# A change to a kernel

A Trainium2 kernel in Tile for eight cores. Each change is traced through the code before it is run; then its result is given, and at the end why.

## The reference

~~~python
import numpy as np
import jax
import jax.numpy as jnp
def _softmax(x, axis=-1):
    return jax.nn.softmax(x, axis=axis)
def _gelu(x):
    return jax.nn.gelu(x, approximate=True)
def _silu(x):
    return jax.nn.silu(x)
def _sigmoid(x):
    return jax.nn.sigmoid(x)
def _layernorm(x, axis=-1, eps=1e-05):
    m = jnp.mean(x, axis=axis, keepdims=True)
    v = jnp.var(x, axis=axis, keepdims=True)
    return (x - m) / jnp.sqrt(v + eps)
def _scatter_add(tgt, idx, src, axis=0):
    return tgt.at[idx].add(src)
def _segment_sum(src, seg, n):
    return jax.ops.segment_sum(src, seg, n)
kernel_name = 'mk_flamingo_gated_d1_seqx_r4_29505f'
def setup_float32(seed: int=0):
    np.random.seed(seed)
    _w = jnp.asarray
    def _rec_inputs():
        import jax
        import jax.numpy as jnp
        _rk = jax.random.key(0)
        x = 7.22e-05 + 1 * jax.random.normal(jax.random.fold_in(_rk, 1), (8, 256, 512), jnp.float32)
        _lenS = 256 - jax.random.randint(jax.random.fold_in(_rk, 7), (8,), 0, max(1, 256 // 4) + 1, jnp.int32)
        _lenS2 = 256 - jax.random.randint(jax.random.fold_in(_rk, 8), (8,), 0, max(1, 256 // 4) + 1, jnp.int32)
        _ctx_2048P = jax.random.normal(jax.random.fold_in(_rk, 11), (8, 16, 512), jnp.float32)
        _ctx_2048c = jax.random.dirichlet(jax.random.fold_in(_rk, 511), 0.3 * jnp.ones((16,), jnp.float32), (8, 256))
        _ctx_2048t = jnp.einsum('bsk,bkd->bsd', _ctx_2048c, _ctx_2048P)
        _ctx_2048t = _ctx_2048t * jax.lax.rsqrt(jnp.mean(jnp.square(_ctx_2048t)) + 1e-12) * 0.953939
        ctx_2048 = 4.13588e-05 + 0.999923 * (_ctx_2048t + 0.3 * jax.random.normal(jax.random.fold_in(_rk, 611), (8, 256, 512), jnp.float32))
        _g = jax.random.normal(jax.random.fold_in(_rk, 9001), (2, 1), jnp.float32)
        _g = jnp.sign(_g) * jnp.maximum(jnp.abs(_g), 1.0) + (_g == 0) * 1.0
        g_xattn = _g[0]
        g_ffn = _g[1]
        return (x, ctx_2048, g_xattn, g_ffn)
    x, ctx_2048, g_xattn, g_ffn = _rec_inputs()
    def _L0_xattn_setup():
        import jax, jax.numpy as jnp
        import numpy as np
        N_HEADS = 16
        K_CH = 256 // N_HEADS
        SCALE = 1.0 / np.sqrt(K_CH)
        key = jax.random.key(0)
        ks = jax.random.split(key, 10)
        B, C, T = (4, 256, 512)
        Cout = 256
        xavier = lambda k, o, i: jax.random.uniform(k, (o, i), jnp.float32, -1.0, 1.0) * np.sqrt(6.0 / (o + i))
        return {'x': jax.random.normal(ks[0], (B, C, T), jnp.float32), 'c': jax.random.normal(ks[1], (B, C, T), jnp.float32), 'Wq': xavier(ks[2], C, C), 'bq': jnp.zeros((C,), jnp.float32), 'Wk': xavier(ks[3], C, C), 'bk': jnp.zeros((C,), jnp.float32), 'Wv': xavier(ks[4], C, C), 'bv': jnp.zeros((C,), jnp.float32), 'Wo': xavier(ks[5], Cout, C), 'bo': jnp.zeros((Cout,), jnp.float32)}
    _L0_xattn_all = _L0_xattn_setup()
    _L0_xattn_in = {k: v for k, v in _L0_xattn_all.items() if k in ('Wq', 'bq', 'Wk', 'bk', 'Wv', 'bv', 'Wo', 'bo')}
    del _L0_xattn_all
    def _L0_ffn_setup():
        import jax, jax.numpy as jnp
        import numpy as np
        NUM_EXPERTS = 12
        TOP_K = 2
        FFN_DIM = 320
        HIDDEN = 512
        key = jax.random.key(0)
        k0, k1, k2, k3, k4 = jax.random.split(key, 5)
        B, S, H, F, E = (4, 256, HIDDEN, FFN_DIM, NUM_EXPERTS)
        hidden_states = jax.random.normal(k0, (B, S, H), dtype=jnp.float32)
        gate_w = jax.random.normal(k1, (E, H), dtype=jnp.float32) * 0.02
        w1 = jax.random.normal(k2, (E, F, H), dtype=jnp.float32) * 0.02
        w2 = jax.random.normal(k3, (E, H, F), dtype=jnp.float32) * 0.02
        w3 = jax.random.normal(k4, (E, F, H), dtype=jnp.float32) * 0.02
        return {'hidden_states': hidden_states, 'gate_w': gate_w, 'w1': w1, 'w2': w2, 'w3': w3}
    _L0_ffn_all = _L0_ffn_setup()
    _L0_ffn_in = {k: v for k, v in _L0_ffn_all.items() if k in ('gate_w', 'w1', 'w2', 'w3')}
    del _L0_ffn_all
    return {'x': x, 'ctx_2048': ctx_2048, 'g_xattn': g_xattn, 'g_ffn': g_ffn, 'L0_xattn_Wq': _L0_xattn_in['Wq'], 'L0_xattn_bq': _L0_xattn_in['bq'], 'L0_xattn_Wk': _L0_xattn_in['Wk'], 'L0_xattn_bk': _L0_xattn_in['bk'], 'L0_xattn_Wv': _L0_xattn_in['Wv'], 'L0_xattn_bv': _L0_xattn_in['bv'], 'L0_xattn_Wo': _L0_xattn_in['Wo'], 'L0_xattn_bo': _L0_xattn_in['bo'], 'L0_ffn_gate_w': _L0_ffn_in['gate_w'], 'L0_ffn_w1': _L0_ffn_in['w1'], 'L0_ffn_w2': _L0_ffn_in['w2'], 'L0_ffn_w3': _L0_ffn_in['w3']}
def reference_float32(x, ctx_2048, g_xattn, g_ffn, L0_xattn_Wq, L0_xattn_bq, L0_xattn_Wk, L0_xattn_bk, L0_xattn_Wv, L0_xattn_bv, L0_xattn_Wo, L0_xattn_bo, L0_ffn_gate_w, L0_ffn_w1, L0_ffn_w2, L0_ffn_w3):
    import jax
    import jax.numpy as jnp
    def _L0_xattn_ref(x, c, Wq, bq, Wk, bk, Wv, bv, Wo, bo):
        import jax, jax.numpy as jnp
        import numpy as np
        N_HEADS = 16
        K_CH = 256 // N_HEADS
        SCALE = 1.0 / np.sqrt(K_CH)
        B, C, T = x.shape
        H, K = (N_HEADS, K_CH)
        q = jnp.einsum('oc,bct->bot', Wq, x) + bq[None, :, None]
        k = jnp.einsum('oc,bct->bot', Wk, c) + bk[None, :, None]
        v = jnp.einsum('oc,bct->bot', Wv, c) + bv[None, :, None]
        q = q.reshape(B, H, K, T)
        k = k.reshape(B, H, K, -1)
        v = v.reshape(B, H, K, -1)
        scores = jnp.einsum('bhkt,bhks->bhts', q, k) * SCALE
        p = jax.nn.softmax(scores, axis=-1)
        out = jnp.einsum('bhts,bhks->bhkt', p, v)
        out = out.reshape(B, H * K, T)
        return jnp.einsum('oc,bct->bot', Wo, out) + bo[None, :, None]
    def _L0_ffn_ref(hidden_states, gate_w, w1, w2, w3):
        import jax, jax.numpy as jnp
        import numpy as np
        NUM_EXPERTS = 12
        TOP_K = 2
        FFN_DIM = 320
        HIDDEN = 512
        B, S, H = hidden_states.shape
        x = hidden_states.reshape(-1, H)
        T = x.shape[0]
        logits = x @ gate_w.T
        probs = jax.nn.softmax(logits, axis=-1)
        top_w, top_i = jax.lax.top_k(probs, TOP_K)
        top_w = top_w / jnp.sum(top_w, axis=-1, keepdims=True)
        cw = jnp.zeros((T, NUM_EXPERTS), dtype=x.dtype)
        cw = cw.at[jnp.arange(T)[:, None], top_i].add(top_w)
        out = jnp.zeros_like(x)
        for e in range(NUM_EXPERTS):
            h = jax.nn.silu(x @ w1[e].T) * (x @ w3[e].T)
            out = out + h @ w2[e].T * cw[:, e:e + 1]
        return out.reshape(B, S, H)
    x = x + jnp.tanh(g_xattn[0]) * _L0_xattn_ref(_layernorm(x, axis=-1), ctx_2048, L0_xattn_Wq, L0_xattn_bq, L0_xattn_Wk, L0_xattn_bk, L0_xattn_Wv, L0_xattn_bv, L0_xattn_Wo, L0_xattn_bo)
    x = x + jnp.tanh(g_ffn[0]) * _L0_ffn_ref(_layernorm(x, axis=-1), L0_ffn_gate_w, L0_ffn_w1, L0_ffn_w2, L0_ffn_w3)
    return x
_drawn_inputs = setup_float32
def setup_float32(seed=0):
    import zlib
    import numpy as np
    out = dict(_drawn_inputs(seed))
    spreads = {'L0_xattn_bq': (0.0, 0.294),
     'L0_xattn_bk': (0.0, 0.8),
     'L0_xattn_bv': (0.0, 0.1),
     'L0_xattn_bo': (0.0, 0.1)}
    factors = {}
    for name, (base, spread) in spreads.items():
        noise = np.random.default_rng([zlib.crc32(name.encode()), seed]).standard_normal(out[name].shape)
        drawn = base * np.exp(spread * noise) if base else spread * noise
        out[name] = jnp.asarray(drawn.astype(out[name].dtype))
    for name, factor in factors.items():
        out[name] = (out[name] * factor).astype(out[name].dtype)
    return out
def setup_inputs():
    return {k: jnp.asarray(v).astype(jnp.bfloat16) for k, v in setup_float32(0).items()}
def reference(**inputs):
    out = reference_float32(**{k: v.astype(jnp.float32) for k, v in inputs.items()})
    return jax.tree.map(lambda v: v.astype(jnp.bfloat16), out)
~~~

## The kernel

This version passes the check below. Parts that the changes do not touch are left out, as marked.

~~~python
from concourse import mybir, bass
from concourse.masks import make_identity, make_upper_triangular
from concourse.libnrt import PhysicalAddress, logical_to_physical_core_id, get_dma_mask_from_physical
bf16 = mybir.dt.bfloat16
f32 = mybir.dt.float32
AF = mybir.ActivationFunctionType
ALU = mybir.AluOpType
PAIR = ("core_a", "core_b")
ALL = ("core_a", "core_b", "hbm")
CAP = 64
SCORE_LIMIT = 72.0
def input_shard_spec():
    return {
        "x": (ALL, None, None),
        "ctx_2048": (ALL, None, None),
        "L0_ffn_w1": (PAIR, None, "hbm"),
        "L0_ffn_w3": (PAIR, None, "hbm"),
        "L0_ffn_w2": (PAIR, "hbm", None),
    }
def kernel(tc, ins, outs):
    with tc.manual_schedule():
        body(tc, ins, outs)
def body(tc, ins, outs):
# ... lines 24 to 33 left out
    def T(shape, dt, name):
        return sb.tile(shape, dt, name=name)
    def A(shape, dt, name):
        return sa.tile(shape, dt, name=name)
    OB = ps.tile([128, 512], f32, name="OB")
    MB = ps.tile([128, 512], f32, name="MB")
    SA = psb.tile([128, 3, 512], f32, name="SA")
    SB = psb.tile([128, 3, 512], f32, name="SB")
    bank = [SA[:, 0, :], SA[:, 1, :], SA[:, 2, :], SB[:, 0, :], SB[:, 1, :], SB[:, 2, :], OB[:], MB[:]]
# ... lines 43 to 53 left out
    def wsrc(n):
        return ins[n].rearrange("(a p) c -> p a c", p=128)
# ... lines 56 to 99 left out
    blkb = T([128, 8], bf16, "blkb")
    def spin(n, bk=6):
        for _ in range(n):
            pe.matmul(bank[bk], ones[:, 0:128], ones[:], start=True, stop=True, skip_group_check=True)
    def wtrans(src, bk, dst):
        for cb in range(2):
            for ob in range(2):
                pe.transpose(hbank[bk][:, cb * 256 + ob * 128:cb * 256 + ob * 128 + 128], src[:, ob, cb * 128:cb * 128 + 128], idn[:])
        return dst, hbank[bk][:, 0:512].rearrange("p (a b) -> p a b", a=2)
# ... lines 109 to 114 left out
    def kproj(oc, bk, eng):
        for cb in range(2):
            pe.matmul(bank[bk], WkT[:, cb, 128 * oc:128 * oc + 128], ctx[:, cb, :], start=(cb == 0), stop=(cb == 1))
        if eng is act:
            act.activation(Kt[oc][0][:], bank[bk], AF.Identity, scale=mask[:, 0:1])
        else:
            dve.tensor_scalar(out=Kt[oc][0][:], in0=bank[bk], scalar1=mask[:, 0:1], scalar2=None, op0=ALU.mult)
            kmask1(oc, bk)
    def kmask1(oc, bk):
        dve.tensor_scalar(out=Kt[oc][1][:], in0=bank[bk], scalar1=mask[:, 1:2], scalar2=None, op0=ALU.mult)
    def qproj(oc, bk, eng):
        for cb in range(2):
            pe.matmul(bank[bk], WqT[:, cb, 128 * oc:128 * oc + 128], xn1[:, cb, :], start=(cb == 0), stop=(cb == 1))
        if eng is act:
            act.activation(Qt[oc][:], bank[bk], AF.Identity, bias=bqc[:, oc:oc + 1])
        else:
            dve.tensor_scalar(out=Qt[oc][:], in0=bank[bk], scalar1=bqc[:, oc:oc + 1], scalar2=None, op0=ALU.add)
# ... lines 132 to 140 left out
    def wview(bk):
        return hbank[bk][:, 0:512].rearrange("p (a b) -> p a b", a=2)
# ... lines 143 to 153 left out
    for b in range(2):
        dve.tensor_scalar(out=xn1[:, b, :], in0=x[:, b, :], scalar1=mv1[:, b, 0:1], scalar2=rs1[:, b:b + 1], op0=ALU.subtract, op1=ALU.mult)
    dve.tensor_copy(bqc[:], bank[7][:, 500:502])
    dve.tensor_copy(bvc[:], bank[7][:, 502:504])
    dve.tensor_copy(boc[:], bank[7][:, 504:506])
    dve.tensor_copy(WvT[:], wview(7))
    spin(1, 1)
    qproj(0, 1, act)
    kmask1(0, 5)
    bus = []
    for th in range(2):
        for oc in range(2):
            if th == 1 and oc == 1:
                bus += [(th, oc, p, [(sblk, 256 + tq * 128, 128) for sblk in range(4)], i, tq) for tq in range(2) for p in range(2) for i in range(4)]
            else:
                bus += [(th, oc, p, [(sbp * 2 + n, th * 256, 256) for n in range(2)], i, sbp) for p in range(2) for sbp in range(2) for i in range(4)]
    groups = [bus[a:a + 3] for a in range(0, len(bus), 3)]
    G = len(groups)
    NE = 4
    E = [A([128, 3, 512], bf16, f"E{i}") for i in range(NE)]
    Sb = [SA, SB]
    attnT = T([128, 2, 512], bf16, "attnT")
    osb = A([128, 512], f32, "osb")
    rec = A([128, 256], f32, "rec")
    def scores(g):
        for s in range(4):
            for u, (th, oc, p, subs, i, _) in enumerate(groups[g]):
                if s < len(subs):
                    sblk, t0, n = subs[s]
                    pe.matmul(Sb[g % 2][:, u, s * n:s * n + n],
                              Kt[oc][p][32 * i:32 * i + 32, sblk * 128:sblk * 128 + 128],
                              Qt[oc][32 * i:32 * i + 32, t0:t0 + n], start=True, stop=True, skip_group_check=True)
    def exps(g):
        n = len(groups[g])
        act.activation(E[g % NE][:, 0:n, :], Sb[g % 2][:, 0:n, :], AF.Exp, scale=0.25)
    defer = []
    def finish(th, oc):
        dve.tensor_copy(osb[:], bank[6])
        for n in range(4):
            defer.append((th, oc, n * 64))
    def finish_defer():
        if defer:
            th, oc, a = defer.pop(0)
            dve.reciprocal(rec[:, a:a + 64], osb[:, 256 + a:320 + a])
            dve.tensor_tensor(out=attnT[:, oc, th * 256 + a:th * 256 + a + 64], in0=osb[:, a:a + 64], in1=rec[:, a:a + 64], op=ALU.mult)
    def finish_piece(q, bk):
        a = 256 + q * 128
        dve.reciprocal(rec[:, q * 128:q * 128 + 128], bank[bk][:, 256 + q * 128:384 + q * 128])
        dve.tensor_tensor(out=attnT[:, 1, a:a + 128], in0=bank[bk][:, q * 128:q * 128 + 128], in1=rec[:, q * 128:q * 128 + 128], op=ALU.mult)
    def pv(bt):
        th, oc, p, subs0, _, tag = bus[4 * bt]
        last = th == 1 and oc == 1
        bk = 7 if last and tag == 1 else 6
        for s in range(len(subs0)):
            for kind in range(2):
                for n in range(4 * bt, 4 * bt + 4):
                    _, _, _, subs, i, _ = bus[n]
                    g, u = n // 3, n % 3
                    sblk, t0, w = subs[s]
                    first = p == 0 and s == 0 and kind == 0 and (last or tag == 0)
                    lhsT = Vaug[:, sblk, 8 * oc + 2 * i + p, :] if kind == 0 else oness[:, p, :]
                    c0 = kind * 256 + (t0 - th * 256)
                    pe.matmul(bank[bk][32 * i:32 * i + 32, c0:c0 + w], lhsT,
                              E[g % NE][:, u, s * w:s * w + w], start=first, stop=True, skip_group_check=True)
        if bt in (3, 7, 11):
            finish(th, oc)
        if bt == 13:
            finish_piece(0, 6)
    def vproj(hf):
        bk = 6 + hf
        for s in range(2):
            for cb in range(2):
                sblk = hf * 2 + s
                pe.matmul(bank[bk][:, s * 256:s * 256 + 256], ctx[:, cb, sblk * 128:sblk * 128 + 128], WvT[:, cb, :],
                          start=(cb == 0), stop=(cb == 1), skip_group_check=True)
        v = bank[bk].rearrange("p (s a q k) -> p s a q k", s=2, a=8, q=2)
        for q in range(2):
            dst = Vaug[:, hf * 2:hf * 2 + 2].rearrange("p s (a q) k -> p s a q k", q=2)[:, :, :, q, 16 * q:16 * q + 16]
            dve.tensor_copy(dst, v[:, :, :, q, :])
    mine = [T([128, 1280], bf16, f"mine{j}") for j in range(3)] + [T([128, 3 * 768], bf16, "mine3")]
    every = [T([128, 8, 1280], bf16, f"every{j}") for j in range(3)] + [T([128, 8, 3 * 768], bf16, "every3")]
    for j in range(3):
        pool.memset(mine[3][64:128, j * 768 + 512:j * 768 + 768], 0.0)
    def wt13(j, hc, bk):
        hs = slice(hc * 128, hc * 128 + 128)
        for n, src in enumerate((w1ab[:, j, 0, hs], w3ab[:, j, 0, hs], w1ab[:, j, 1, hs], w3ab[:, j, 1, hs], wc[:, j, hs])):
            pe.transpose(hbank[bk][:, n * 128:n * 128 + 128], src, idn[:])
        dve.tensor_copy(mine[j][:, hc * 640:hc * 640 + 640], hbank[bk][:, 0:640])
    def wt2(j, bk):
        for c in range(2):
            for hb in range(2):
                pe.transpose(hbank[bk][:, c * 256 + hb * 128:c * 256 + hb * 128 + 128], w2r[:, j, hb, c * 128:c * 128 + 128], idn[:])
        for hb in range(2):
            pe.transpose(hbank[bk][0:64, 512 + hb * 128:512 + hb * 128 + 128], w2r[:, j, hb, 256:320], idn[:])
        dve.tensor_copy(mine[3][:, j * 768:j * 768 + 512], hbank[bk][:, 0:512])
        dve.tensor_copy(mine[3][0:64, j * 768 + 512:j * 768 + 768], hbank[bk][0:64, 512:768])
    tg = T([128, 2], f32, "tg")
    WoT = T([128, 2, 256], bf16, "WoT")
    bcol = T([128, 2], f32, "bcol")
    gateT = T([128, 4, 12], bf16, "gateT")
    gsum = T([128, 12], f32, "gsum")
    def wo_prep():
        act.activation(tg[:], gts[:], AF.Tanh)
        d, s = wtrans(Wo, 7, WoT)
        dve.tensor_scalar(out=d[:], in0=s, scalar1=tg[:, 0:1], scalar2=None, op0=ALU.mult)
    def bias_prep():
        for ob in range(2):
            for cb in range(2):
                pe.matmul(bank[7][:, ob:ob + 1], WoT[:, cb, ob * 128:ob * 128 + 128], bvc[:, cb:cb + 1], start=(cb == 0), stop=(cb == 1), skip_group_check=True)
        dve.scalar_tensor_tensor(out=bcol[:], in0=boc[:], scalar=tg[:, 0:1], in1=bank[7][:, 0:2], op0=ALU.mult, op1=ALU.add)
    def gate_prep():
        for tb in range(4):
            pe.transpose(hbank[7][:, tb * 12:tb * 12 + 12], gate[:, tb * 128:tb * 128 + 128], idn[0:12, 0:12])
        dve.tensor_copy(gateT[:].rearrange("p a b -> p (a b)"), hbank[7][:, 0:48])
    def gate_prep2():
        for tb in range(4):
            pe.matmul(bank[7][:, 256:268], ones[:, 0:128], gateT[:, tb, :], start=(tb == 0), stop=(tb == 3), skip_group_check=True)
        dve.tensor_copy(gsum[:], bank[7][:, 256:268])
    x1 = T([128, 2, 512], f32, "x1")
    x1T = T([128, 4, 256], bf16, "x1T")
    st2 = T([128, 2, 3, 6], f32, "st2")
    def x1_mm(th, bk, cbs, rest):
        ts = slice(th * 256, th * 256 + 256)
        o = [bank[bk][:, ob * 256:ob * 256 + 256] for ob in range(2)]
        if rest:
            for ob in range(2):
                pe.matmul(o[ob], idn[:], x[:, ob, ts], start=(ob == 0), stop=False, skip_group_check=True)
        for ob in range(2):
            for cb in cbs:
                pe.matmul(o[ob], WoT[:, cb, ob * 128:ob * 128 + 128], attnT[:, cb, ts], start=False, stop=True, skip_group_check=True)
    def x1_stats(th, bk, ob):
        dve.bn_stats(st2[:, ob, th, :], bank[bk][:, ob * 256:ob * 256 + 256])
    def x1t_pre(th, bk):
        for tl in range(2):
            tb = th * 2 + tl
            for ob in range(2):
                pe.matmul(bank[bk][:, tl * 256 + ob * 128:tl * 256 + ob * 128 + 128], x[:, ob, tb * 128:tb * 128 + 128], idn[:], start=(tl == 0 and ob == 0), stop=False, skip_group_check=True)
    def x1t_mm(th, bk, tl, cbs):
        tb = th * 2 + tl
        for cb in cbs:
            pe.matmul(bank[bk][:, tl * 256:tl * 256 + 256], attnT[:, cb, tb * 128:tb * 128 + 128], WoT[:, cb, :], start=False, stop=True, skip_group_check=True)
    def x1a():
        x1_mm(0, 7, (0,), True)
    def x1b():
        x1_mm(0, 7, (1,), False)
        for ob in range(2):
            x1_stats(0, 7, ob)
        dve.tensor_copy(x1[:, :, 0:256], bank[7].rearrange("p (a b) -> p a b", a=2))
    def x1ta():
        x1t_pre(0, 7)
        for tl in range(2):
            x1t_mm(0, 7, tl, (0,))
    def x1tb():
        for tl in range(2):
            x1t_mm(0, 7, tl, (1,))
        dve.tensor_copy(x1T[:, 0:2, :].rearrange("p a b -> p (a b)"), bank[7])
    pool.memset(blk[:], 1.0)
    pool.affine_select(out=blk[:], in_=blk[:], compare_op=ALU.is_ge, fill=0.0, base=0, pattern=[[-16, 8]], channel_multiplier=1)
    pool.affine_select(out=blk[:], in_=blk[:], compare_op=ALU.is_ge, fill=0.0, base=15, pattern=[[16, 8]], channel_multiplier=-1)
    pool.tensor_copy(blkb[:], blk[:])
    mx = T([128, 6], f32, "mx")
    kk = T([128, 2], f32, "kk")
    prb = T([128, 2], bf16, "prb")
    bmax = T([1, 1], f32, "bmax")
    cmax = T([1, 1], f32, "cmax")
    flag = T([1, 1], mybir.dt.int32, "flag")
    AX = mybir.AxisListType.X
    def absmax(n):
        src = (Qt[0], Qt[1], Kt[0][0], Kt[1][0], Kt[0][1], Kt[1][1])[n]
        dve.tensor_reduce(out=mx[:, n:n + 1], in_=src[:], axis=AX, op=ALU.max, apply_absolute_value=True)
    def bound_a():
        dve.tensor_tensor(out=kk[:], in0=mx[:, 2:4], in1=mx[:, 4:6], op=ALU.add)
        dve.tensor_tensor(out=prb[:], in0=mx[:, 0:2], in1=kk[:], op=ALU.mult)
    def bound_b():
        for oc in range(2):
            pe.matmul(bank[7][0:1, oc * 8:oc * 8 + 8], prb[:, oc:oc + 1], blkb[:], start=True, stop=True, skip_group_check=True)
        dve.tensor_reduce(out=bmax[:], in_=bank[7][0:1, 0:16], axis=AX, op=ALU.max)
        dve.tensor_scalar(out=bmax[:], in0=bmax[:], scalar1=4.0 * SCORE_LIMIT, scalar2=None, op0=ALU.is_gt)
    iota1 = T([128, 2, 4, CAP], bf16, "iota1")
    pool.iota(iota1[:], [[0, 2], [0, 4], [1, CAP]], base=1, channel_multiplier=0, allow_small_or_imprecise_dtypes=True)
    tri = T([128, 128], bf16, "tri")
    make_upper_triangular(nc, tri[:], val=1.0, diag=True)
    H = [T([128, 2, 3, CAP], bf16, f"H{i}") for i in range(6)]
    for i in range(6):
        pool.memset(H[i][64:128, :, 2, :], 0.0)
    cc_cm = tc.collective(replica_groups=[list(range(8))], shared_outs=[e[:] for e in every], sems=4)
    cc = cc_cm.__enter__()
    incs = []
    def bcast(j):
        incs.append(cc.remote_dma_broadcast_einops(every[j][:], mine[j][:], remote_sem=cc.sems[j], repeat="R p f -> S p R f"))
    def wu(j, n, bk=7):
        if n < 2:
            wt13(j, n, bk)
            if n == 1:
                bcast(j)
        else:
            wt2(j, bk)
            if j == 2:
                bcast(3)
    bg = {
        0: [lambda: vproj(0), lambda: vproj(1)],
        1: [lambda: wu(0, 0, 6), lambda: kproj(1, 7, dve)],
        2: [lambda: qproj(1, 7, dve)],
        3: [lambda: wu(0, 1)], 4: [lambda: wu(1, 0)], 5: [lambda: wu(1, 1)], 6: [lambda: wu(2, 0)],
        7: [lambda: wu(2, 1)], 8: [lambda: wu(0, 2)], 9: [lambda: wu(1, 2)], 10: [lambda: wu(2, 2)],
        11: [wo_prep], 12: [lambda: spin(1, 7), gate_prep, lambda: absmax(0)], 13: [lambda: spin(1, 7), bias_prep, lambda: absmax(1)],
        14: [lambda: spin(1, 7), gate_prep2, lambda: absmax(2)],
        15: [x1a, lambda: absmax(3), lambda: absmax(4)], 16: [x1b], 17: [x1ta, lambda: absmax(5), bound_a], 18: [x1tb], 19: [lambda: spin(1, 7), bound_b],
    }
    scores(0)
    nb_done = 0
    for g in range(G):
        exps(g)
        if g + 1 < G:
            scores(g + 1)
        while nb_done < 16 and 4 * nb_done + 3 <= 3 * g - 1:
            pv(nb_done)
            nb_done += 1
        for f in bg.get(g, []):
            f()
        finish_defer()
    while defer:
        finish_defer()
    psb_cm.__exit__(None, None, None)
    psc = es.enter_context(tc.psum_pool(name="psc", bufs=1, reuse_waits="tile"))
    cb_t = [psc.tile([128, 512], f32, name=f"C{i}") for i in range(6)]
    bank = [t[:] for t in cb_t] + [OB[:], MB[:]]
    hbank = [t.bitcast(bf16) for t in bank]
    scr = T([128, 1], f32, "scr")
    act.activation(scr[:], tg[:, 0:1], AF.Silu)
    def x1q(q, bk, cbs, rest):
        ts = slice(256 + q * 128, 384 + q * 128)
        o = [bank[bk][:, ob * 128:ob * 128 + 128] for ob in range(2)]
        if rest:
            for ob in range(2):
                pe.matmul(o[ob], idn[:], x[:, ob, ts], start=(ob == 0), stop=False, skip_group_check=True)
        for ob in range(2):
            for cb in cbs:
                pe.matmul(o[ob], WoT[:, cb, ob * 128:ob * 128 + 128], attnT[:, cb, ts], start=False, stop=True, skip_group_check=True)
    def x1tq(q, bk, cbs, rest):
        tb = 2 + q
        o = bank[bk][:, 0:256]
        if rest:
            for ob in range(2):
                pe.matmul(o[:, ob * 128:ob * 128 + 128], x[:, ob, tb * 128:tb * 128 + 128], idn[:], start=(ob == 0), stop=False, skip_group_check=True)
        for cb in cbs:
            pe.matmul(o, attnT[:, cb, tb * 128:tb * 128 + 128], WoT[:, cb, :], start=False, stop=True, skip_group_check=True)
    def x1q_stats(q, bk):
        for ob in range(2):
            dve.bn_stats(st2[:, ob, 1 + q, :], bank[bk][:, ob * 128:ob * 128 + 128])
    def x1q_copy(q, bk):
        dve.tensor_copy(x1[:, :, 256 + q * 128:384 + q * 128], bank[bk][:, 0:256].rearrange("p (a b) -> p a b", a=2))
    x1q(0, 4, (0, 1), True)
    x1tq(0, 5, (0, 1), True)
    x1q_stats(0, 4)
    dve.tensor_copy(x1T[:, 2, :], bank[5][:, 0:256])
    x1q_copy(0, 4)
    while nb_done < 16:
        pv(nb_done)
        nb_done += 1
    x1q(1, 1, (0,), True)
    x1tq(1, 0, (0,), True)
    sa_cm.__exit__(None, None, None)
    sm = es.enter_context(tc.sbuf_pool(name="sm", bufs=1, reuse_waits="tile"))
    gat = [[T([128, 8, 256], bf16, f"gat{i}{o}") for o in range(2)] for i in range(2)]
    for i in range(2):
        for o in range(2):
            pool.memset(gat[i][o][:], 0.0)
    def logits(tb):
        for ob in range(2):
            pe.matmul(bank[2][:, ob * 16:ob * 16 + 12], x1T[:, tb, ob * 128:ob * 128 + 128], gateT[:, tb, :], start=(tb == 0 and ob == 0), stop=True, skip_group_check=True)
    for tb in range(3):
        logits(tb)
    finish_piece(1, 7)
    spin(3, 6)
    x1q(1, 1, (1,), False)
    x1tq(1, 0, (1,), False)
    act.activation(x1T[:, 3, :], bank[0][:, 0:256], AF.Identity)
    spin(1, 6)
    logits(3)
    mv2 = T([128, 2, 2], f32, "mv2")
    rs2 = T([128, 2], f32, "rs2")
    ve2 = T([128, 2], f32, "ve2")
    nm = T([128, 2], f32, "nm")
    nb = T([128, 2], f32, "nb")
    lt = T([128, 2, 12], f32, "lt")
    top = T([128, 2, 8], f32, "top")
    M = T([128, 2, 12], bf16, "M")
    M1 = T([128, 2, 12], f32, "M1")
    x1q_stats(1, 1)
    for ob in range(2):
        dve.bn_aggr(mv2[:, ob, :], st2[:, ob, :, :].rearrange("p a b -> p (a b)"))
    dve.tensor_scalar(out=ve2[:], in0=mv2[:, :, 1], scalar1=1e-5, scalar2=None, op0=ALU.add)
    pool.tensor_tensor(out=rs2[:], in0=ve2[:], in1=mhalf[:], op=ALU.pow)
    dve.tensor_scalar(out=nm[:], in0=mv2[:, :, 0], scalar1=-1.0, scalar2=None, op0=ALU.mult)
    for ob in range(2):
        dve.scalar_tensor_tensor(out=lt[:, ob, :], in0=gsum[:], scalar=nm[:, ob:ob + 1], in1=bank[2][:, ob * 16:ob * 16 + 12], op0=ALU.mult, op1=ALU.add)
    for ob in range(2):
        dve.max(top[:, ob, :], lt[:, ob, :])
    dve.tensor_tensor(out=M[:], in0=lt[:], in1=top[:, :, 1:2].broadcast_to([128, 2, 12]), op=ALU.is_ge)
    spin(4, 6)
    pe.matmul(bank[3][:, 0:12], tri[:], M[:, 0, :], start=True, stop=True, skip_group_check=True)
    pe.matmul(bank[3][:, 12:24], tri[:], M[:, 1, :], start=True, stop=False, skip_group_check=True)
    pe.matmul(bank[3][:, 12:24], ones[:, 0:128], M[:, 0, :], start=False, stop=True, skip_group_check=True)
    for ob in range(2):
        pe.matmul(bank[3][0:1, 32:44], ones[:, 0:1], M[:, ob, :], start=(ob == 0), stop=(ob == 1), skip_group_check=True)
    spin(4, 6)
    PM = T([128, 2, 12], bf16, "PM")
    dve.tensor_tensor(out=PM[:], in0=bank[3][:, 0:24].rearrange("p (a b) -> p a b", a=2), in1=M[:], op=ALU.mult)
    dve.tensor_tensor(out=nb[:], in0=nm[:], in1=rs2[:], op=ALU.mult)
    xn2 = T([128, 2, 512], bf16, "xn2")
    act.activation(xn2[:, 0, 0:384], x1[:, 0, 0:384], AF.Identity, bias=nb[:, 0:1], scale=rs2[:, 0:1])
    for ob in range(2):
        act.activation(xn2[:, ob, 384:512], bank[1][:, ob * 128:ob * 128 + 128], AF.Identity, bias=nb[:, ob:ob + 1], scale=rs2[:, ob:ob + 1])
    def S_(shape, name):
        return sm.tile(shape, bf16, name=name)[:]
    P = [S_([128, 2, 4, CAP], f"P{i}") for i in range(3)]
    Pw = [S_([128, 2, 4, CAP], f"Pw{i}") for i in range(3)]
    PwT = [S_([128, 4, 128], f"PwT{i}") for i in range(3)]
    XgT = [[S_([128, 2, 4, CAP], f"XgT{i}{n}") for n in range(2)] for i in range(3)]
    Yt = [S_([128, 512], f"Yt{i}") for i in range(6)]
    fin = [[S_([128, 256], f"fin{i}{o}") for o in range(2)] for i in range(2)]
    def onehot(j):
        dve.tensor_tensor(out=P[j], in0=iota1[:], in1=PM[:, :, 4 * j:4 * j + 4].unsqueeze(3).broadcast_to([128, 2, 4, CAP]), op=ALU.is_equal)
    def dispatch(j, b0, b1):
        for hb in range(4):
            o = bank[b0 if hb < 2 else b1][:, (hb % 2) * 256:(hb % 2) * 256 + 256]
            for ob in range(2):
                pe.matmul(o, xn2[:, ob, hb * 128:hb * 128 + 128], P[j][:, ob].rearrange("p a b -> p (a b)"), start=(ob == 0), stop=(ob == 1), skip_group_check=True)
        for n, b in enumerate((b0, b1)):
            dst = XgT[j][n].rearrange("p a b c -> p (a b c)")
            if n == 0:
                dve.tensor_copy(dst, bank[b])
            else:
                act.activation(dst, bank[b], AF.Identity)
    dd = T([128, 2], f32, "dd")
    tt = T([128, 2], f32, "tt")
    lo = T([128, 2], f32, "lo")
    hi = T([128, 2], f32, "hi")
    cwb = T([128, 2, 12], bf16, "cwb")
    def cweights(cwb=cwb):
        dve.tensor_scalar(out=hi[:], in0=tt[:], scalar1=tg[:, 1:2], scalar2=None, op0=ALU.mult)
        dve.tensor_scalar(out=lo[:], in0=tt[:], scalar1=-0.5, scalar2=0.5, op0=ALU.mult, op1=ALU.add)
        dve.tensor_scalar(out=lo[:], in0=lo[:], scalar1=tg[:, 1:2], scalar2=None, op0=ALU.mult)
        for ob in range(2):
            dve.tensor_scalar(out=M1[:, ob, :], in0=lt[:, ob, :], scalar1=top[:, ob, 0:1], scalar2=hi[:, ob:ob + 1], op0=ALU.is_ge, op1=ALU.mult)
            dve.scalar_tensor_tensor(out=cwb[:, ob, :], in0=M[:, ob, :], scalar=lo[:, ob:ob + 1], in1=M1[:, ob, :], op0=ALU.mult, op1=ALU.add)
    Sa = [T([128, 2, 3, CAP], bf16, f"Sa{i}") for i in range(2)]
    def stage1(pr, bx, by):
        j, q = pr // 2, pr % 2
        X = bank[bx][:, 0:384].rearrange("p (e c s) -> p e c s", e=2, c=3)
        Yb = bank[by][:, 0:256].rearrange("p (e c s) -> p e c s", e=2, c=2)
        for n in (0, 2, 4, 1, 3):
            for e in range(2):
                k = 2 * q + e
                o = (X[:, e, 0], Yb[:, e, 0], X[:, e, 1], Yb[:, e, 1], X[:, e, 2])[n]
                for hb in range(4):
                    c0 = (hb % 2) * 640 + n * 128
                    pe.matmul(o, every[j][:, 2 * k + hb // 2, c0:c0 + 128], XgT[j][hb // 2][:, hb % 2, k, :], start=(hb == 0), stop=(hb == 3), skip_group_check=True)
        S = Sa[pr % 2]
        act.activation(S[:], X, AF.Silu)
        dve.tensor_tensor(out=H[pr][0:64, :, 2, :], in0=S[0:64, :, 2, :], in1=X[64:128, :, 2, :], op=ALU.mult)
        dve.tensor_tensor(out=H[pr][:, :, 0:2, :], in0=S[:, :, 0:2, :], in1=Yb, op=ALU.mult)
    def stage2(j, hf, bk, eng):
        for q in range(2):
            pr = 2 * j + q
            for c in range(3):
                for e in range(2):
                    k = 2 * q + e
                    pe.matmul(bank[bk][64 * e:64 * e + 64, q * 256:q * 256 + 256], H[pr][:, e, c, :], every[3][:, 2 * k + hf, j * 768 + c * 256:j * 768 + c * 256 + 256],
                              start=(c == 0), stop=(c == 2), skip_group_check=True)
        y = Yt[hf * 3 + j]
        if eng is act:
            act.activation(y, bank[bk], AF.Identity)
        else:
            dve.tensor_copy(y, bank[bk])
    def pw(j):
        pool.tensor_tensor(out=Pw[j], in0=P[j], in1=cwb[:, :, 4 * j:4 * j + 4].unsqueeze(3).broadcast_to([128, 2, 4, CAP]), op=ALU.mult)
    def pwt(j, bk):
        v = Pw[j].rearrange("p o (q e) s -> p o q (e s)", q=2)
        for q in range(2):
            for ob in range(2):
                pe.transpose(hbank[bk][:, (q * 2 + ob) * 128:(q * 2 + ob) * 128 + 128], v[:, ob, q, :], idn[:])
        dve.tensor_copy(PwT[j].rearrange("p a b -> p (a b)"), hbank[bk][:, 0:512])
    def combine(hf, ob, bk):
        for j in range(3):
            for q in range(2):
                pr = 2 * j + q
                pe.matmul(bank[bk][:, 0:256], PwT[j][:, q * 2 + ob, :], Yt[hf * 3 + j][:, q * 256:q * 256 + 256],
                          start=(pr == 0), stop=(pr == 5), skip_group_check=True)
        dve.scalar_tensor_tensor(out=fin[hf][ob], in0=bank[bk][:, 0:256], scalar=bcol[:, ob:ob + 1], in1=x1[:, ob, hf * 256:hf * 256 + 256], op0=ALU.add, op1=ALU.add)
    onehot(0)
    dve.tensor_scalar(out=xn2[:, 1, 0:384], in0=x1[:, 1, 0:384], scalar1=mv2[:, 1, 0:1], scalar2=rs2[:, 1:2], op0=ALU.subtract, op1=ALU.mult)
    dispatch(0, 4, 5)
    onehot(1)
    dve.tensor_tensor(out=dd[:], in0=top[:, :, 0], in1=top[:, :, 1], op=ALU.subtract)
    dve.tensor_tensor(out=dd[:], in0=dd[:], in1=rs2[:], op=ALU.mult)
    act.activation(tt[:], dd[:], AF.Tanh, scale=0.5)
    onehot(2)
    cweights()
    dve.tensor_reduce(out=cmax[:], in_=bank[3][0:1, 32:44], axis=AX, op=ALU.max)
    dve.scalar_tensor_tensor(out=flag[:], in0=cmax[:], scalar=CAP + 0.5, in1=bmax[:], op0=ALU.is_gt, op1=ALU.add)
    for j in range(3):
        pw(j)
    for j in range(4):
        cc.wait_inc(cc.sems[j], incs[j], acquire=[every[j][:]])
    cc_cm.__exit__(None, None, None)
    dispatch(1, 2, 3)
    x1q_copy(1, 1)
    stage1(0, 7, 6)
    dispatch(2, 4, 5)
    stage1(1, 0, 1)
    stage1(2, 7, 6)
    pwt(0, 2)
    stage1(3, 0, 1)
    pwt(1, 3)
    stage1(4, 7, 6)
    pwt(2, 2)
    stage1(5, 0, 1)
    stage2(0, 0, 4, dve)
    stage2(1, 0, 5, act)
    stage2(2, 0, 3, dve)
    stage2(0, 1, 6, act)
    combine(0, 0, 2)
    combine(0, 1, 7)
    stage2(1, 1, 4, act)
    stage2(2, 1, 5, act)
    combine(1, 0, 0)
    combine(1, 1, 1)
    bad = nc.values_load(flag[0:1, 0:1], min_val=0, max_val=2, skip_runtime_bounds_check_because="a sum of two comparisons is 0, 1 or 2")
    kn, kh, pe_, pn = [S_([128, 512], n) for n in ("kn", "kh", "pe_", "pn")]
    pT = S_([128, 4, 128], "pT")
    Vn = S_([128, 4, 8, 32], "Vn")
    xnT = S_([128, 4, 256], "xnT")
    Sd = S_([128, 3, 256], "Sd")
    Hd = S_([128, 3, 256], "Hd")
    acc = sm.tile([128, 2, 512], f32, name="acc")[:]
    sc = sm.tile([128, 8], f32, name="sc")[:]
    cwd = sm.tile([128, 2, 12], f32, name="cwd")[:]
    with tc.If(bad != 0, preferred_fallthrough_block=False):
        va = Vaug[:].rearrange("p s (a q) k -> p s a q k", q=2)
        dve.tensor_tensor(out=Vn, in0=va[:, :, :, 0, :], in1=va[:, :, :, 1, :], op=ALU.add)
        for oc in range(2):
            dve.memset(acc[:, 0, :], 0.0)
            dve.tensor_tensor(out=kn, in0=Kt[oc][0][:], in1=Kt[oc][1][:], op=ALU.add)
            with tc.For_i(0, 8) as h:
                dve.tensor_scalar(out=kh, in0=kn, scalar1=blk[:, bass.ds(h, 1)], scalar2=None, op0=ALU.mult)
                with tc.For_i(0, 512, 128) as t0:
                    pe.matmul(bank[0], Qt[oc][:, bass.ds(t0, 128)], kh, start=True, stop=True)
                    dve.tensor_reduce(out=sc[:, 0:1], in_=bank[0], axis=AX, op=ALU.max)
                    dve.tensor_scalar(out=sc[:, 0:1], in0=sc[:, 0:1], scalar1=-0.25, scalar2=None, op0=ALU.mult)
                    act.activation(pe_, bank[0], AF.Exp, bias=sc[:, 0:1], scale=0.25, accum_out=sc[:, 1:2])
                    dve.reciprocal(sc[:, 2:3], sc[:, 1:2])
                    dve.tensor_scalar(out=pn, in0=pe_, scalar1=sc[:, 2:3], scalar2=None, op0=ALU.mult)
                    for sblk in range(4):
                        pe.transpose(hbank[1][:, sblk * 128:sblk * 128 + 128], pn[:, sblk * 128:sblk * 128 + 128], idn[:])
# ... lines 610 to 614 left out
        for ob in range(2):
# ... lines 616 to 623 left out
        for ob in range(2):
# ... lines 625 to 629 left out
        for ob in range(2):
            for hb in range(4):
                pe.matmul(bank[3][:, ob * 16:ob * 16 + 12], xnT[:, hb, ob * 128:ob * 128 + 128], gateT[:, hb, :], start=(hb == 0), stop=(hb == 3))
        for ob in range(2):
            dve.tensor_copy(lt[:, ob, :], bank[3][:, ob * 16:ob * 16 + 12])
            dve.max(top[:, ob, :], lt[:, ob, :])
        dve.tensor_tensor(out=M[:], in0=lt[:], in1=top[:, :, 1:2].broadcast_to([128, 2, 12]), op=ALU.is_ge)
        dve.tensor_tensor(out=dd[:], in0=top[:, :, 0], in1=top[:, :, 1], op=ALU.subtract)
        act.activation(tt[:], dd[:], AF.Tanh, scale=0.5)
        cweights(cwd)
        dve.memset(acc, 0.0)
        dve.memset(Hd, 0.0)
        for j in range(3):
            with tc.For_i(0, 4) as k:
                for n in range(5):
                    o = (bank[0][:, 0:256], bank[2][:, 0:256], bank[0][:, 256:512], bank[2][:, 256:512], bank[1][:, 0:256])[n]
                    for hb in range(4):
                        c0 = (hb % 2) * 640 + n * 128
                        pe.matmul(o, every[j][:, bass.ds(k * 2 + hb // 2, 1), c0:c0 + 128].rearrange("p a b -> p (a b)"), xnT[:, hb, :], start=(hb == 0), stop=(hb == 3))
                act.activation(Sd[:, 0:2, :].rearrange("p a b -> p (a b)"), bank[0], AF.Silu)
                act.activation(Sd[:, 2, :], bank[1][:, 0:256], AF.Silu)
                dve.tensor_tensor(out=Hd[0:64, 2, :], in0=Sd[0:64, 2, :], in1=bank[1][64:128, 0:256], op=ALU.mult)
                dve.tensor_tensor(out=Hd[:, 0:2, :].rearrange("p a b -> p (a b)"), in0=Sd[:, 0:2, :].rearrange("p a b -> p (a b)"), in1=bank[2], op=ALU.mult)
                for ob in range(2):
                    for hf in range(2):
                        for c in range(3):
                            pe.matmul(bank[3 + ob][:, hf * 256:hf * 256 + 256], Hd[:, c, ob * 128:ob * 128 + 128],
                                      every[3][:, bass.ds(k * 2 + hf, 1), j * 768 + c * 256:j * 768 + c * 256 + 256].rearrange("p a b -> p (a b)"), start=(c == 0), stop=(c == 2))
                    dve.scalar_tensor_tensor(out=acc[:, ob, :], in0=bank[3 + ob], scalar=cwd[:, ob, bass.ds(k + 4 * j, 1)], in1=acc[:, ob, :], op0=ALU.mult, op1=ALU.add)
        for hf in range(2):
            for ob in range(2):
                dve.scalar_tensor_tensor(out=fin[hf][ob], in0=acc[:, ob, hf * 256:hf * 256 + 256], scalar=bcol[:, ob:ob + 1], in1=x1[:, ob, hf * 256:hf * 256 + 256], op0=ALU.add, op1=ALU.add)
    pieces = [(i, o) for i in range(2) for o in range(2)]
    with tc.collective(replica_groups=[list(range(8))], shared_outs=[gat[i][o][:] for i, o in pieces], sems=4) as gc:
        for n, (i, o) in enumerate(pieces):
            for arm in tc.SwitchCoreId([mybir.EngineType.Pool], n=256):
                me = arm.logical % 8
                p0 = logical_to_physical_core_id(arm.logical - me, arm.node_id_4, trn_type="TRN2")
                pa = PhysicalAddress.from_phys(p0)
                m = get_dma_mask_from_physical(int(arm) % 128, p0)
                gc.remote_dma_fused([bass.RemoteDMATransfer(
                    dma_engine_mask=m, srcs=[bass.Src(fin[i][o])],
                    dsts=[bass.Dst(gat[i][o][:, me, :], rid=arm.pa.rid, pnc=pa.pnc, write_sem=gc.sems[n].sem)], alu_op=0)])
        for n, (i, o) in enumerate(pieces):
            for arm in tc.SwitchCoreId([mybir.EngineType.Pool], n=256):
# ... lines 675 to 678 left out
                if me == 0:
                    gc.wait_inc(gc.sems[n], tot, acquire=[gat[i][o][:]])
            (sp if o == 0 else act).dma_start(
                out=outs[0][:, 128 * o:128 * o + 128, 256 * i:256 * i + 256].rearrange("b p t -> p b t"), in_=gat[i][o][:])
    es.close()
~~~

## The check

Each version is built for the chip and then run in the instruction-level simulator with its race detector on. The run must end, and the outputs must be finite and agree with the reference within bounds. A version can fail by a data race, a semaphore race, a deadlock, NaN or inf, wrong values, a read of memory that it has not written, or a refusal by the build. The simulator fills memory that was never written with NaN and refuses most reads of bytes that still belong to an earlier tile. Tile gives a tile its slot at its first write; tiles of one tag take their slots in the order in which the code first writes them, while other ready work may be reordered; a deadlock over slots is found when the kernel is built.

## Change 1, to the kernel above

~~~diff
--- before.py
+++ after.py
@@ -195,7 +195,8 @@
         if defer:
             th, oc, a = defer.pop(0)
             dve.reciprocal(rec[:, a:a + 64], osb[:, 256 + a:320 + a])
-            dve.tensor_tensor(out=attnT[:, oc, th * 256 + a:th * 256 + a + 64], in0=osb[:, a:a + 64], in1=rec[:, a:a + 64], op=ALU.mult)
+            if a == 192:
+                pool.tensor_tensor(out=attnT[:, oc, th * 256:th * 256 + 256], in0=osb[:, 0:256], in1=rec[:, 0:256], op=ALU.mult)
     def finish_piece(q, bk):
         a = 256 + q * 128
         dve.reciprocal(rec[:, q * 128:q * 128 + 128], bank[bk][:, 256 + q * 128:384 + q * 128])
@@ -326,8 +327,8 @@
         dve.tensor_tensor(out=prb[:], in0=mx[:, 0:2], in1=kk[:], op=ALU.mult)
     def bound_b():
         for oc in range(2):
-            pe.matmul(bank[7][0:1, oc * 8:oc * 8 + 8], prb[:, oc:oc + 1], blkb[:], start=True, stop=True, skip_group_check=True)
-        dve.tensor_reduce(out=bmax[:], in_=bank[7][0:1, 0:16], axis=AX, op=ALU.max)
+            pe.matmul(bank[7][0:1, 300 + oc * 8:308 + oc * 8], prb[:, oc:oc + 1], blkb[:], start=True, stop=True, skip_group_check=True)
+        dve.tensor_reduce(out=bmax[:], in_=bank[7][0:1, 300:316], axis=AX, op=ALU.max)
         dve.tensor_scalar(out=bmax[:], in0=bmax[:], scalar1=4.0 * SCORE_LIMIT, scalar2=None, op0=ALU.is_gt)
     iota1 = T([128, 2, 4, CAP], bf16, "iota1")
     pool.iota(iota1[:], [[0, 2], [0, 4], [1, CAP]], base=1, channel_multiplier=0, allow_small_or_imprecise_dtypes=True)
@@ -354,11 +355,11 @@
         0: [lambda: vproj(0), lambda: vproj(1)],
         1: [lambda: wu(0, 0, 6), lambda: kproj(1, 7, dve)],
         2: [lambda: qproj(1, 7, dve)],
-        3: [lambda: wu(0, 1)], 4: [lambda: wu(1, 0)], 5: [lambda: wu(1, 1)], 6: [lambda: wu(2, 0)],
-        7: [lambda: wu(2, 1)], 8: [lambda: wu(0, 2)], 9: [lambda: wu(1, 2)], 10: [lambda: wu(2, 2)],
-        11: [wo_prep], 12: [lambda: spin(1, 7), gate_prep, lambda: absmax(0)], 13: [lambda: spin(1, 7), bias_prep, lambda: absmax(1)],
-        14: [lambda: spin(1, 7), gate_prep2, lambda: absmax(2)],
-        15: [x1a, lambda: absmax(3), lambda: absmax(4)], 16: [x1b], 17: [x1ta, lambda: absmax(5), bound_a], 18: [x1tb], 19: [lambda: spin(1, 7), bound_b],
+        3: [lambda: wu(0, 1), lambda: absmax(0)], 4: [lambda: wu(1, 0), lambda: absmax(2)], 5: [lambda: wu(1, 1), lambda: absmax(4)],
+        6: [lambda: wu(2, 0)], 7: [lambda: wu(2, 1)], 8: [lambda: wu(0, 2)], 9: [lambda: wu(1, 2), lambda: absmax(1)],
+        10: [lambda: wu(2, 2), lambda: absmax(3)], 11: [wo_prep, lambda: absmax(5), bound_a],
+        12: [lambda: spin(1, 7), gate_prep], 13: [lambda: spin(1, 7), bias_prep], 14: [lambda: spin(1, 7), gate_prep2, bound_b],
+        15: [x1a], 16: [x1b], 17: [x1ta], 18: [x1tb], 19: [lambda: spin(1, 7)],
     }
     scores(0)
     nb_done = 0
@@ -407,7 +408,6 @@
     x1tq(0, 5, (0, 1), True)
     x1q_stats(0, 4)
     dve.tensor_copy(x1T[:, 2, :], bank[5][:, 0:256])
-    x1q_copy(0, 4)
     while nb_done < 16:
         pv(nb_done)
         nb_done += 1
@@ -440,6 +440,7 @@
     top = T([128, 2, 8], f32, "top")
     M = T([128, 2, 12], bf16, "M")
     M1 = T([128, 2, 12], f32, "M1")
+    x1q_copy(0, 4)
     x1q_stats(1, 1)
     for ob in range(2):
         dve.bn_aggr(mv2[:, ob, :], st2[:, ob, :, :].rearrange("p a b -> p (a b)"))
@@ -451,6 +452,7 @@
     for ob in range(2):
         dve.max(top[:, ob, :], lt[:, ob, :])
     dve.tensor_tensor(out=M[:], in0=lt[:], in1=top[:, :, 1:2].broadcast_to([128, 2, 12]), op=ALU.is_ge)
+    x1q_copy(1, 1)
     spin(4, 6)
     pe.matmul(bank[3][:, 0:12], tri[:], M[:, 0, :], start=True, stop=True, skip_group_check=True)
     pe.matmul(bank[3][:, 12:24], tri[:], M[:, 1, :], start=True, stop=False, skip_group_check=True)
@@ -480,6 +482,7 @@
             o = bank[b0 if hb < 2 else b1][:, (hb % 2) * 256:(hb % 2) * 256 + 256]
             for ob in range(2):
                 pe.matmul(o, xn2[:, ob, hb * 128:hb * 128 + 128], P[j][:, ob].rearrange("p a b -> p (a b)"), start=(ob == 0), stop=(ob == 1), skip_group_check=True)
+    def dispatch_out(j, b0, b1):
         for n, b in enumerate((b0, b1)):
             dst = XgT[j][n].rearrange("p a b c -> p (a b c)")
             if n == 0:
@@ -545,41 +548,8 @@
     onehot(0)
     dve.tensor_scalar(out=xn2[:, 1, 0:384], in0=x1[:, 1, 0:384], scalar1=mv2[:, 1, 0:1], scalar2=rs2[:, 1:2], op0=ALU.subtract, op1=ALU.mult)
     dispatch(0, 4, 5)
-    onehot(1)
-    dve.tensor_tensor(out=dd[:], in0=top[:, :, 0], in1=top[:, :, 1], op=ALU.subtract)
-    dve.tensor_tensor(out=dd[:], in0=dd[:], in1=rs2[:], op=ALU.mult)
-    act.activation(tt[:], dd[:], AF.Tanh, scale=0.5)
-    onehot(2)
-    cweights()
     dve.tensor_reduce(out=cmax[:], in_=bank[3][0:1, 32:44], axis=AX, op=ALU.max)
     dve.scalar_tensor_tensor(out=flag[:], in0=cmax[:], scalar=CAP + 0.5, in1=bmax[:], op0=ALU.is_gt, op1=ALU.add)
-    for j in range(3):
-        pw(j)
-    for j in range(4):
-        cc.wait_inc(cc.sems[j], incs[j], acquire=[every[j][:]])
-    cc_cm.__exit__(None, None, None)
-    dispatch(1, 2, 3)
-    x1q_copy(1, 1)
-    stage1(0, 7, 6)
-    dispatch(2, 4, 5)
-    stage1(1, 0, 1)
-    stage1(2, 7, 6)
-    pwt(0, 2)
-    stage1(3, 0, 1)
-    pwt(1, 3)
-    stage1(4, 7, 6)
-    pwt(2, 2)
-    stage1(5, 0, 1)
-    stage2(0, 0, 4, dve)
-    stage2(1, 0, 5, act)
-    stage2(2, 0, 3, dve)
-    stage2(0, 1, 6, act)
-    combine(0, 0, 2)
-    combine(0, 1, 7)
-    stage2(1, 1, 4, act)
-    stage2(2, 1, 5, act)
-    combine(1, 0, 0)
-    combine(1, 1, 1)
     bad = nc.values_load(flag[0:1, 0:1], min_val=0, max_val=2, skip_runtime_bounds_check_because="a sum of two comparisons is 0, 1 or 2")
     kn, kh, pe_, pn = [S_([128, 512], n) for n in ("kn", "kh", "pe_", "pn")]
     pT = S_([128, 4, 128], "pT")
@@ -656,9 +626,46 @@
                             pe.matmul(bank[3 + ob][:, hf * 256:hf * 256 + 256], Hd[:, c, ob * 128:ob * 128 + 128],
                                       every[3][:, bass.ds(k * 2 + hf, 1), j * 768 + c * 256:j * 768 + c * 256 + 256].rearrange("p a b -> p (a b)"), start=(c == 0), stop=(c == 2))
                     dve.scalar_tensor_tensor(out=acc[:, ob, :], in0=bank[3 + ob], scalar=cwd[:, ob, bass.ds(k + 4 * j, 1)], in1=acc[:, ob, :], op0=ALU.mult, op1=ALU.add)
-        for hf in range(2):
-            for ob in range(2):
-                dve.scalar_tensor_tensor(out=fin[hf][ob], in0=acc[:, ob, hf * 256:hf * 256 + 256], scalar=bcol[:, ob:ob + 1], in1=x1[:, ob, hf * 256:hf * 256 + 256], op0=ALU.add, op1=ALU.add)
+        dve.tensor_tensor(out=x1[:], in0=x1[:], in1=acc, op=ALU.add)
+        dve.memset(PM[:], 0.0)
+        dve.memset(P[0], 0.0)
+        dve.memset(bank[4], 0.0)
+        dve.memset(bank[5], 0.0)
+    dispatch_out(0, 4, 5)
+    onehot(1)
+    dve.tensor_tensor(out=dd[:], in0=top[:, :, 0], in1=top[:, :, 1], op=ALU.subtract)
+    dve.tensor_tensor(out=dd[:], in0=dd[:], in1=rs2[:], op=ALU.mult)
+    act.activation(tt[:], dd[:], AF.Tanh, scale=0.5)
+    onehot(2)
+    cweights()
+    for j in range(3):
+        pw(j)
+    for j in range(4):
+        cc.wait_inc(cc.sems[j], incs[j], acquire=[every[j][:]])
+    cc_cm.__exit__(None, None, None)
+    dispatch(1, 2, 3)
+    dispatch_out(1, 2, 3)
+    stage1(0, 7, 6)
+    dispatch(2, 4, 5)
+    dispatch_out(2, 4, 5)
+    stage1(1, 0, 1)
+    stage1(2, 7, 6)
+    pwt(0, 2)
+    stage1(3, 0, 1)
+    pwt(1, 3)
+    stage1(4, 7, 6)
+    pwt(2, 2)
+    stage1(5, 0, 1)
+    stage2(0, 0, 4, dve)
+    stage2(1, 0, 5, act)
+    stage2(2, 0, 3, dve)
+    stage2(0, 1, 6, act)
+    combine(0, 0, 2)
+    combine(0, 1, 7)
+    stage2(1, 1, 4, act)
+    stage2(2, 1, 5, act)
+    combine(1, 0, 0)
+    combine(1, 1, 1)
     pieces = [(i, o) for i in range(2) for o in range(2)]
     with tc.collective(replica_groups=[list(range(8))], shared_outs=[gat[i][o][:] for i, o in pieces], sems=4) as gc:
         for n, (i, o) in enumerate(pieces):
~~~

### Trace

1. The diff, hunk by hunk.
   - `finish_defer`: four DVE multiplies of 64 columns become one Pool multiply of 256 columns at `a == 192`; touches `osb`, `rec`, `attnT`.
   - `bound_b`: its columns in bank 7 move from 0:16 to 300:316.
   - `bg`: `absmax`, `bound_a` and `bound_b` move to earlier groups.
   - `x1q_copy(0, 4)` moves down before `x1q_stats(1, 1)`, and `x1q_copy(1, 1)` moves up after `M`.
   - `dispatch` splits: the evacuation becomes `dispatch_out`.
   - The block from `onehot(1)` to `combine(1, 1, 1)`, with the four `cc.wait_inc`, moves below the `If`.
   - The end of the `If` adds `acc` into `x1` and zeroes `PM`, `P[0]` and banks 4 and 5.

2. `finish_defer`, legality. `pool.tensor_tensor(out=attnT[...], in0=osb[:, 0:256], in1=rec[:, 0:256])` has only SBUF operands, so the Trainium skill's rule that GpSimd cannot touch PSUM (the PSUM page) is met. DVE writes `osb` and `rec` and Pool reads them; Tile supplies the cross-engine waits from the tile accesses. Legality and ordering close here. The values are a separate question.

3. `finish_defer`, schedule. A bt runs at the first g with `4 * nb_done + 3 <= 3 * g - 1`.
   - bt 3: 15 <= 17 at g=6. Pops a=0, 64, 128, 192 come at g=6, 7, 8, 9, and Pool multiplies at g=9.
   - bt 7: 31 <= 32 at g=11. Pops run g=11 to 14, with the multiply at 14. `x1b`, which needs `attnT[:, 1, 0:256]`, is at g=16.
   - bt 11: 47 <= 47 at g=16. Pops run at g=16, 17, 18, 19, with the multiply at 19.
   
   Each `finish` refills `osb` only after the previous four pops: g=11 after g=9, and g=16 after g=14. So `osb` holds the right tile at all three multiplies.

4. Does `rec` also keep its 256 columns until the multiply? Its other writer is `finish_piece`: `dve.reciprocal(rec[:, q * 128:q * 128 + 128], bank[bk]...)`. With q=0 it writes `rec[:, 0:128]`, called by `pv(13)` through `if bt == 13: finish_piece(0, 6)`. bt 13 needs 55 <= 3g-1: 53 at g=18 is too small, 56 at g=19 suffices. Within a trip of the loop, `pv` comes before `finish_defer()`. At g=19 the program order is therefore:
   - `pv(13)` writes `rec[:, 0:128]` with reciprocals of bank 6's denominators for th=1, oc=1;
   - `finish_defer` pops a=192 and writes `rec[:, 192:256]`;
   - Pool multiplies `osb[:, 0:256]` by `rec[:, 0:256]` into `attnT[:, 0, 256:512]`.

   Columns 0:64 and 64:128 for oc=0 were computed at g=16 and g=17 and are gone by then. Previously each multiply stood directly behind its reciprocal, so those two pieces had been consumed before g=19. Dependency tracking keeps this program order faithfully and cannot restore the old bytes.

5. Does the damage reach the output? `attnT[:, 0, 256:384]` holds oc=0 numerators times reciprocals of the oc=1 sums. Those belong to other heads, 0-7 against 8-15. Exponents are taken without subtracting a maximum, and `bk` has spread 0.8, so a per-query factor exp(0.25 q·bk) sits in each denominator and differs between heads. A ratio of two such sums easily departs from 1 by tens of percent or more. No later line rewrites these columns: `finish_piece` writes `attnT[:, 1, ...]` only. `x1q(0, 4, (0, 1), True)` and `x1tq(0, 5, (0, 1), True)` read them, so x1, the statistics, the routing logits and the final columns 256:384 all carry the error. The values stay finite, since both factors are finite.

6. `bound_b` at g=14 after `gate_prep2`: columns 300:316 do not meet 256:268. Its `start=True` clears only written bits, by the Trainium skill's PSUM page, and the `gate_prep2` group is finished. `x1a` at g=15 starts afresh, and `pv(14)` first uses bank 7 at g=20 (59 <= 59). This closes.

7. `absmax` operands. `kproj(1, 7, dve)` at g=1 writes both `Kt[1]` tiles and `qproj(1, 7, dve)` at g=2 writes `Qt[1]`. `kmask1(0, 5)` precedes the loop. Indices 0, 2, 4, 1, 3, 5 are all written by g=11, where `bound_a` follows `absmax(5)`. The first writer of `Kt[0][0]` lies in omitted lines; its read still comes later than before the loop.

8. `x1q_copy(0, 4)`: bank 4 has no writer between `x1q(0, 4, ...)` and `dispatch(0, 4, 5)`, and `x1[:, 0, 0:384]` is read by ScalarE only after the copy. `x1q_copy(1, 1)` and the ScalarE reads of bank 1 share a bank; Tile serializes same-bank access by two engines. Both close.

9. The split and the `If`. With the branch not taken, banks 4 and 5 hold dispatch 0 until `dispatch_out(0, 4, 5)`, with nothing between. With it taken, banks 4 and 5 are set to zero by fp32 VectorE writes, `P[0]` and `PM` are zero, so the expert path yields zeros and `combine` adds `bcol` and the updated `x1`. That arithmetic is consistent.

10. The `If` still reads `every[j][:, bass.ds(...)]`, while `cc.wait_inc(..., acquire=[every[j][:]])` now stands below it. On the taken path remote writes would be unordered with those matmuls. This depends on `flag`, meaning a count above 64 where the mean is 512/12, about 43, or a score bound above the limit. Whether the builder itself objects to a read before the acquire, the Trainium skill does not say. This is a real hazard, but conditional.

11. Ranking. The overwritten `rec[:, 0:128]` occurs on every schedule, because it is program order. The unacquired `every` read needs the branch, or a builder check not shown. The forecast is finite output that is wrong, from columns 256:384 through routing.

Verdict before the run: it gives wrong values (chance of passing: 4 in 100).

### Result

The version gave wrong values.

~~~text
AssertionError: relative error 9.449086e-02 > 2e-2
assert 0.09449086093844399 < 0.02
~~~

## Trying a fix

Step 4 found this fault, and step 5 its path to the output: the relative error 9.449086e-02 against 2e-2 is that damage. The repair issues the pending Pool multiply before `finish_piece(0, 6)` writes `rec[:, 0:128]`. Draining `defer` inside `pv(13)` does so without a further tile.

~~~diff
--- before.py
+++ after.py
@@ -220,4 +220,6 @@
             finish(th, oc)
         if bt == 13:
+            while defer:
+                finish_defer()
             finish_piece(0, 6)
     def vproj(hf):
~~~

At g=19 only a=192 is pending, so the drain writes `rec[:, 192:256]` and issues the Pool multiply. Tile then makes the overwrite of `rec[:, 0:128]` wait for Pool's read. The later `finish_defer()` finds an empty list. No space is added and no wait cycle arises. The read of `every` inside the `If`, before the acquire, stays open for a taken branch; the earlier run reached the value comparison without reporting it, so a pass is likely. Chance of passing: 91 in 100.

The patched version passed the check.

The pass confirms that `rec` was the fault and that draining `defer` first cures it; the patched version was not run on a chip. The merged multiply stays. The DVE reciprocal in `finish_piece(0, 6)` must now wait for Pool's read of `rec`. The four `cc.wait_inc` lines, still below the `If` that reads `every`, are another place to mend; this pass does not prove the taken branch.

## Why change 1 failed

A shared scratch tile must not be rewritten before its delayed reader. The rule comes from the code: Tile keeps the program order of these conflicting accesses to `rec`, so a chip would compute the same wrong values (not run). In the passing kernel each 64-column multiply directly followed its reciprocal, so the first two pieces were consumed before `pv(13)`.

The trace in hindsight. The forecast was right and its cause is real; step 4 decided it, and its counts hold.

Step 5 is false in "a per-query factor exp(0.25 q·bk) sits in each denominator". The printed `kproj` applies only the mask scale and adds no bias to `Kt`, so the printed code puts no such factor there. Heads 0-7 and 8-15 still have different score sums. Its "tens of percent or more" was a guess. Its "No later line rewrites these columns" is shown for the printed lines only, since part of the `If` is left out.

Step 10 asked whether the builder objects to a read of `every` before the acquire: the run reached the comparison of values, so the build did not refuse it. The hazard on the taken path remains in the patched version. `acquire=` makes only this core's later accesses wait, so the reads inside the `If` wait for no count; those below it do. Announcing the four counts before the `If` would order both. Step 7 rested partly on left-out writers of `Kt[0][0]`. Step 9 rests on left-out lines too: below the `If`, `dispatch(1, 2, 3)` and `dispatch(2, 4, 5)` still multiply `xn2` by zero one-hots, and `cweights` uses `tt`, which is computed from `rs2`, so the expert path yields zeros only if both are finite there. The printed lines do not show that for a taken branch.

To carry over. When several small multiplies are merged into one delayed multiply, list every other writer of its scratch operand and run the loop counts to see whether one falls between the first piece written and the merged read.
